# A change to a kernel

A Trainium2 kernel in raw Bass. Each change is traced through the code before it is run; then its result is given, and at the end why.

## The inputs

From the reference program:

~~~python
kernel_name = 'mk_conv_preact_d1_conv_nchw256_f8da57'
_drawn_inputs = setup_inputs
def setup_inputs(seed: int = 0):
    np.random.seed(seed)
    _w = jnp.asarray
    def _rec_inputs():
        import jax
        import jax.numpy as jnp
        _gk = jax.random.key(seed)
        x = 7.22e-05 + 1 * jax.random.normal(jax.random.fold_in(_gk, 1), (8, 256, 64, 64), jnp.float32)
        return x
    x = _rec_inputs()
    def _L0_conv_setup():
        import jax, jax.numpy as jnp
        import numpy as np
        H = 8
        DK = 64
        L = 64
        BN_EPS = 1e-05
        def calc_reindexing_tensor(l, Lr):
            x = jnp.arange(l)[:, None, None]
            i = jnp.arange(l)[None, :, None]
            r = jnp.arange(-(Lr - 1), Lr)[None, None, :]
            return ((i - x == r) & (jnp.abs(i - x) <= Lr)).astype(jnp.float32)
        key = jax.random.key(seed)
        ks = jax.random.split(key, 6)
        b, c, x, y = (8, 256, 64, 64)
        dim_hidden = H * DK
        return {'img': jax.random.normal(ks[0], (b, c, x, y), jnp.float32), 'w_qkv': jax.random.normal(ks[1], (dim_hidden * 3, c), jnp.float32) * 0.02, 'w_out': jax.random.normal(ks[2], (c, dim_hidden), jnp.float32) * 0.02, 'b_out': jnp.zeros((c,), jnp.float32), 'rel_rows': jax.random.normal(ks[3], (2 * L - 1, DK), jnp.float32), 'rel_columns': jax.random.normal(ks[4], (2 * L - 1, DK), jnp.float32), 'bn_gamma': jnp.ones((DK,), jnp.float32), 'bn_beta': jnp.zeros((DK,), jnp.float32)}
    _L0_conv_all = _L0_conv_setup()
    _L0_conv_in = {k: v for k, v in _L0_conv_all.items() if k in ('w_qkv', 'w_out', 'b_out', 'rel_rows', 'rel_columns', 'bn_gamma', 'bn_beta', )}
    del _L0_conv_all
    return {
        "x": x,
        "L0_conv_w_qkv": _L0_conv_in["w_qkv"],
        "L0_conv_w_out": _L0_conv_in["w_out"],
        "L0_conv_b_out": _L0_conv_in["b_out"],
        "L0_conv_rel_rows": _L0_conv_in["rel_rows"],
        "L0_conv_rel_columns": _L0_conv_in["rel_columns"],
        "L0_conv_bn_gamma": _L0_conv_in["bn_gamma"],
        "L0_conv_bn_beta": _L0_conv_in["bn_beta"],
    }
def setup_inputs(seed=0):
    import zlib
    import numpy as np
    out = dict(_drawn_inputs(seed))
    spreads = {'L0_conv_b_out': (0.0, 0.8), 'L0_conv_bn_gamma': (1.0, 0.2), 'L0_conv_bn_beta': (0.0, 0.1)}
    factors = {}
    for name, (base, spread) in spreads.items():
        noise = np.random.default_rng([zlib.crc32(name.encode()), seed]).standard_normal(out[name].shape)
        drawn = base * np.exp(spread * noise) if base else spread * noise
        out[name] = jnp.asarray(drawn.astype(out[name].dtype))
    for name, factor in factors.items():
        out[name] = (out[name] * factor).astype(out[name].dtype)
    return out
~~~

## The kernel

This version passes the check below. Parts that the changes do not touch are left out, as marked.

~~~python
from contextlib import ExitStack
import concourse.bass as bass
from concourse import mybir
F32 = mybir.dt.float32
F16 = mybir.dt.float16
ALU = mybir.AluOpType
ACT = mybir.ActivationFunctionType
AX = mybir.AxisListType
P = 128
GN_EPS = 1e-5
BN_EPS = 1e-5
TINY = 1e-30
# ... lines 13 to 17 left out
XB = 2
def attention_kernel(nc, x, w_qkv_t, w_out_t, b_out, rel_rows_t, rel_cols_t, gamma, beta,
                     ident_in, group_in, parity_in, out):
    NB, C, H, W = x.shape
    CC = C // P
    DK = rel_rows_t.shape[0]
    HID = w_out_t.shape[0]
    HP = HID // P
    PIX = H * W
    HALF = W // 2
    NT = NB * HP
    NREL = 2 * W - 1
    assert DK == 64 and H == 64 and W == 64 and CC == 2 and HP == 4
    x_chunks = x.rearrange("b (c p) h w -> b c p (h w)", p=P)
    out_chunks = out.rearrange("b (c p) h w -> b c p (h w)", p=P)
    q_dram = nc.dram_tensor("q_scratch", (NT, 2, DK, 2, 2, H * HALF), F16, kind="Internal").ap()
    y_dram = nc.dram_tensor("y_scratch", (NT, 2, HALF, 2, DK, H), F32, kind="Internal").ap()
    c_dram = nc.dram_tensor("ctx_scratch", (NT, P, DK), F32, kind="Internal").ap()
    TERMS = ((0, 0), (0, 1), (1, 0))
    KV, Q, SX, YH = 16, 8, 8, 8
    def turn_of(first=False, final=False):
        order = [("kv", 0, i) for i in range(KV)] if first else []
        for hp in range(HP):
            for i in range(Q):
                order.append(("q", hp, i))
                if i % 2 == 1 and not (first and hp == 0):
                    order += [("yh", hp - 1, i - 1), ("yh", hp - 1, i)]
            if final and hp == HP - 1:
                order += [("sx", hp, i) for i in range(SX)] + [("yh", hp, i) for i in range(YH)]
            elif hp == HP - 1 or (first and hp == 0):
# ... lines 48 to 53 left out
    first_turn, loop_turn, final_turn = turn_of(first=True), turn_of(), turn_of(final=True)
# ... lines 55 to 59 left out
        kind, hp, i = key
        order = final_turn if isinstance(b, int) and b == NB - 1 else loop_turn
# ... lines 62 to 64 left out
    with ExitStack() as top:
# ... lines 66 to 69 left out
        def sem(name, c=top):
            return c.enter_context(nc.semaphore(name))
        bank = ps("bank", [P, BANKS2, BANK])
        CTX, SMALL = BANKS, BANKS + 1
        ctx_ps, small_ps, gn_ps = bank[:, CTX, :], bank[:, SMALL, 0:2 * P], bank[:, SMALL, 2 * P:2 * P + 4]
        scale_all = sb("scale_all", [P, 4], F32)
        inv_all = sb("inv_all", [P, 4], F32)
        factors = sb("factors", [P, 4], F32)
        rc_both = sb("rc_both", [P, P], F16)
        rc_rest = sb("rc_rest", [P, P], F16)
# ... lines 80 to 89 stand in the diff
        bias = sb("bias", [P, CC], F32)
        gam = sb("gam", [P, 1], F32)
        bet = sb("bet", [P, 1], F32)
        x_f = sb("x_f", [P, CC, PIX], F32)
        y_in = [sem(f"y_in{k}") for k in range(2)]
        p1 = ExitStack()
        w_hi = sb("w_hi", [P, CC, 3 * HID], F16, p1)
        w_lo = sb("w_lo", [P, CC, 3 * HID], F16, p1)
        rr_hi = sb("rr_hi", [P, 2 * P], F16, p1)
        rr_lo = sb("rr_lo", [P, 2 * P], F16, p1)
# ... lines 100 to 102 left out
        with ExitStack() as st, nc.Block() as block:
# ... lines 104 to 116 left out
            def _(sp):
# ... lines 118 to 125 left out
                for c in range(CC):
                    sp.dma_start(x_f[:, c, :], x_chunks[0, c]).then_inc(x_in, 16)
                for g in range(2):
                    half = slice(g * 64, g * 64 + 64)
# ... lines 130 to 143 left out
            def _(dve):
# ... lines 145 to 152 left out
                for g in range(2):
                    s = slice(g * 64, g * 64 + 64)
                    dve.tensor_copy(rr_f[s, g * P:g * P + NREL], rel_in[s, 0, :]).then_inc(s_zero, 1)
                dve.wait_ge(s_zero, 4)
                for n, t in enumerate((w_f[:, :, :], rr_f[:, :], rel_in[:, 1, :], wo_f[:, :, :])):
# ... lines 158 to 170 left out
                for k, (src, hi, lo) in enumerate(((w_f[:, :, :], w_hi[:, :, :], w_lo[:, :, :]),
                                                   (rr_f[:, :], rr_hi[:, :], rr_lo[:, :]))):
                    dve.wait_ge(s_hi, k + 1)
                    dve.scalar_tensor_tensor(lo, src, inv_all[:, k:k + 1], hi,
# ... lines 175 to 180 left out
            def _(act):
                act.wait_ge(s_sc, 2)
                for k, (src, hi) in enumerate(((w_f[:, :, :], w_hi[:, :, :]), (rr_f[:, :], rr_hi[:, :]),
                                               (rel_in[:, 1, :], rc_both[:, 0:NREL]))):
                    act.activation(hi, src, ACT.Copy, scale=inv_all[:, k:k + 1]).then_inc(s_hi, 1)
        with p1, nc.Block() as block:
            x_hi = sb("x_hi", [P, CC, 2, H, HALF], F16, p1)
            x_lo = sb("x_lo", [P, CC, 2, H, HALF], F16, p1)
# ... lines 189 to 194 left out
            q_hi = sb("q_hi", [P, 2, H // XB, HALF, XB], F16, p1)
            q_lo = sb("q_lo", [P, 2, H // XB, HALF, XB], F16, p1)
            sx_hi = sb("sx_hi", [P, 2 * HALF, H], F16, p1)
            sx_lo = sb("sx_lo", [P, 2 * HALF, H], F16, p1)
            yst = sb("yst", [P, YST, 8, H], F32, p1)
            k_max = sb("k_max", [P, 8, P], F32, p1)
            ybn = sb("ybn", [P, HP, YH, 6], F32, p1)
# ... lines 202 to 214 left out
            filled = sem("filled", p1)
            hi_done = sem("hi_done", p1)
            freed = sem("freed", p1)
# ... lines 218 to 222 left out
            x_hi_b = sem("x_hi_b", p1)
            x_lo_done = sem("x_lo_done", p1)
# ... lines 225 to 234 left out
            ctx_out = sem("ctx_out", p1)
            ctx_st = sem("ctx_st", p1)
            q_st = sem("q_st", p1)
            y_st = [sem(f"y_st{s}", p1) for s in range(YST)]
            y_stats = sem("y_stats", p1)
            yh_begun = sem("yh_begun", p1)
            init = sem("init", p1)
            NXC = 4
            XC = PIX // NXC
            XR = H // NXC
            NBN = 16 + 1 + 2 + 2 + 1 + 4 + 2
            def evacuated(b, key):
                return at(b, key) + (BANKS + 1)
            def bank_of(order, n):
                return (n - SHIFT if order is first_turn else n) % BANKS
            def bank_free(order, n):
                if order is first_turn or n >= BANKS:
                    return 1
                tail = NF % BANKS
                return 1 + BANKS - (tail if n < tail else tail + BANKS)
            def chain(order, n):
                start = [(h, n - order.index(("q", h, 0))) for h in range(HP)]
                return [(h, j) for h, j in start if 0 <= j < 24]
            TURN_MAX, COLUMN_MAX, SPREAD_MAX, COPY_MAX = 4, 5, 7, 8
            SHIFT_AT = {9: 0, 11: 1, 13: 2, 15: 3}
            EXP_AT = {11: 0, 13: 1, 15: 2, 17: 3}
            P_HI_AT = {13: 0, 15: 1, 17: 2, 19: 3}
            P_LO_AT = {17: 0, 19: 1, 21: 2, 23: 3}
            def x_piece(c, j):
                return x_f[:, c, j * XC:j * XC + XC].rearrange("p (x g y) -> p g x y", g=2, y=HALF)
            def turns(eng, turn):
                turn(0, first_turn)
                for b in range(1, NB - 1):
                    turn(b, loop_turn)
                turn(NB - 1, final_turn)
            xh_kv = [t[:, :, :, :, :].rearrange("p c g x y -> p c y (g x)") for t in (x_hi, x_lo)]
            w_kv = [t[:, :, HID:3 * HID].rearrange("p c (t n) -> p c t n", t=2) for t in (w_hi, w_lo)]
            @block.sync
            def _(sp):
# ... lines 274 to 280 stand in the diff
                def store_y(b, hp, i):
                    sp.wait_ge(freed, evacuated(b, ("yh", hp, i)))
                    k, g = i // 2, i % 2
                    sp.dma_start(y_dram[b * HP + hp, g, 8 * k:8 * k + 8].rearrange("y h e x -> (h e) y x"),
                                 yst[:, i % YST, :, :]).then_inc(y_st[i % YST], 16)
                def store_context(t):
                    sp.wait_ge(ctx_out, t * 3 + 4)
                    sp.dma_start(c_dram[t], cst[:, :]).then_inc(ctx_st, 16)
                def turn(b, order):
                    if order is not final_turn:
                        sp.wait_ge(x_lo_done, (b + 1) * (CC * NXC))
                        load_x(b + 1)
                    else:
                        sp.wait_ge(x_lo_done, NB * (CC * NXC))
                        for k in range(YST):
                            sp.wait_ge(y_st[k], 16 * (1 + 2 * YH // YST))
                        load_y(sp, 0, 0)
# ... lines 298 to 323 stand in the diff
                sp.wait_ge(x_in, 16 * CC * NB)
            @block.tensor
            def _(pe):
                def pairs(outs, lhs, rhs, first, last, **kw):
                    for n, (a, m) in enumerate(TERMS):
                        mm = pe.matmul(outs, lhs[a], rhs[m], start=first and n == 0,
                                       stop=last and n == 2, **kw)
                    return mm
                def gn_groups(nth):
                    pe.wait_ge(bn_done, nth * NBN + 21)
                    pe.matmul(gn_ps[:, 0:4], group[:, :], mv[:, :, :].rearrange("p c k -> p (c k)"),
                              start=True, stop=True).then_inc(gn_sum, 1)
                pe.sem_inc(ctx_done, 1)
                gn_groups(0)
                def context_piece(b, hp, piece):
# ... lines 339 to 343 left out
                    for y2 in range(4 * piece, 4 * piece + 4):
                        for k, (a, m) in enumerate(TERMS):
# ... lines 346 to 350 left out
                def turn(b, order):
                    for n, (kind, hp, i) in enumerate(order):
                        N = at(b, (kind, hp, i))
                        r = bank_of(order, n)
                        pe.wait_ge(freed, N + bank_free(order, n))
                        if kind == "kv":
                            if hp % HP == 0 and i == 0:
                                image = b + hp // HP
                                pe.wait_ge(x_lo_done, (image + 1) * (CC * NXC))
                            for j in range(2):
                                y2, c0 = 2 * i + j, (hp % HP) * P
                                for c in range(CC):
                                    mm = pairs(bank[:, r, j * 256:j * 256 + 256],
                                               [s[:, c, y2] for s in xh_kv],
# ... lines 365 to 371 stand in the diff
                                        ww = (w_hi, w_lo)[a][:, c, hp * P + h2 * 64:hp * P + h2 * 64 + 64]
                                        mm = pe.matmul(bank[g * 64:g * 64 + 64, r, :], ww,
                                                       (x_hi, x_lo)[m][:, c, g, x0:x0 + 16, :],
# ... lines 375 to 381 stand in the diff
                                    for g in range(2):
                                        mm = pe.matmul(bank[g * 64:g * 64 + 64, r, j * 64:j * 64 + 64],
                                                       (rr_hi, rr_lo)[a][:, g * P + H - 1 - xx:g * P + H - 1 - xx + 64],
                                                       (q_hi, q_lo)[m][:, :, xx // XB, :, xx % XB],
                                                       start=k == 0, stop=k == 2)
                        elif i % 2 == 0:
                            if i == 0:
                                pe.wait_ge(freed, evacuated(b, ("sx", hp, SX - 1)))
                            pe.wait_ge(freed, N + 1 + bank_free(order, n + 1))
                            pe.sem_inc(yh_begun, 1)
                            banks = (r, bank_of(order, n + 1))
                            for j in range(8):
                                y2 = 4 * i + j
                                for k, (a, m) in enumerate(TERMS):
                                    for g in range(2):
                                        half = slice(g * 64, g * 64 + 64)
                                        for h2 in range(2):
                                            own = slice(h2 * 64, h2 * 64 + 64)
                                            mm = pe.matmul(bank[own, banks[g], j * 64:j * 64 + 64],
                                                           (v_hi, v_lo)[a][half, hp % 2, y2, own],
                                                           (sx_hi, sx_lo)[m][half, h2 * HALF + y2, :],
                                                           start=k == 0, stop=k == 2)
                                        if j == 7 and k == 2 and g == 0:
                                            mm.then_inc(filled, 1)
                        if kind != "yh" or i % 2 == 0:
                            mm.then_inc(filled, 1)
                        for h, j in chain(order, n):
                            t = b * HP + h
                            if j < 8 and j % 2 == 1 and not (order is first_turn and h == 0):
                                context_piece(b, h - 1, j - 1)
                                context_piece(b, h - 1, j)
                            if j == TURN_MAX:
                                if order is first_turn and h == 0:
                                    pe.wait_ge(bn_done, 22)
                                if h == 3 and order is not final_turn:
# ... lines 417 to 419 left out
                            if j == SPREAD_MAX:
                                pe.wait_ge(max_done, t * 3 + 2)
                                if h == 2 and order is not final_turn:
# ... lines 423 to 430 left out
            def _(act):
                def split_x(nth, piece):
                    act.wait_ge(x_norm, nth * 8 + piece * CC + 1)
                    act.activation(x_hi[:, 0, :, piece * XR:piece * XR + XR, :], x_piece(0, piece),
                                   ACT.Copy).then_inc(x_hi_a, 1)
                for piece in range(NXC):
                    split_x(0, piece)
                act.wait_ge(init, 4)
                def turn(b, order):
                    for n, (kind, hp, i) in enumerate(order):
                        t = b * HP + hp
                        r = bank_of(order, n)
                        src = bank[:, r, :]
# ... lines 444 to 450 stand in the diff
                        if kind == "kv":
                            v = src.rearrange("p (j t n) -> p j t n", j=2, t=2)
                            act.activation(k_f[:, hp % 2, 2 * i:2 * i + 2, :], v[:, :, 0, :], ACT.Copy)
# ... lines 454 to 460 stand in the diff
                        elif kind == "sx":
                            act.activation(sx_hi[:, :, 8 * i:8 * i + 8], src.rearrange("p (x h) -> p h x", x=8),
                                           ACT.Copy).then_inc(hi_done, 1)
                        else:
                            act.activation(yst[:, i % YST, :, :].rearrange("p y x -> p (y x)"), src,
                                           ACT.Copy).then_inc(hi_done, 1)
                        for h, j in chain(order, n):
                            c = (b * HP + h) * 4
                            if j in EXP_AT:
                                c4 = EXP_AT[j]
# ... lines 471 to 473 left out
                            if j in P_HI_AT:
# ... lines 475 to 477 left out
                                s = slice(8 * c4, 8 * c4 + 8)
                                act.activation(p_hi[:, s, :], k_f[:, h % 2, s, :], ACT.Copy).then_inc(p_hi_done, 1)
                        if kind == "q" and hp == HP - 1 and i % 2 == 1 and order is not final_turn:
                            split_x(b + 1, i // 2)
                turns(act, turn)
            def context_out(dve, t):
# ... lines 484 to 487 left out
                for g in range(2):
                    s = slice(g * 64, g * 64 + 64)
# ... lines 490 to 492 left out
            def _(dve):
# ... lines 494 to 497 left out
                dve.sem_inc(freed, BANKS)
                dve.sem_inc(ctx_out, 1)
                def image_stats(b, hp):
                    n = (b if hp > 0 else b - 1) * 4
                    dve.wait_ge(freed, evacuated(b, ("yh", hp, YH - 1)))
# ... lines 503 to 509 left out
                def gn_stats(nth, k):
# ... lines 511 to 513 left out
                    dve.bn_stats(bn6[:, c, j, :], x_f[:, c, j * 512:j * 512 + 512]).then_inc(bn_done, 1)
# ... lines 515 to 542 left out
                def gn_apply(nth, k):
# ... lines 544 to 546 left out
                    s = x_f[:, c, j * XC:j * XC + XC]
                    dve.tensor_scalar(s, s, rstd[:, c:c + 1], nbias[:, c:c + 1],
                                      ALU.mult, ALU.add).then_inc(x_norm, 1)
                def split_x(nth, j):
                    s = slice(j * XR, j * XR + XR)
# ... lines 552 to 565 left out
                def turn(b, order):
                    for n, (kind, hp, i) in enumerate(order):
                        t = b * HP + hp
                        src = bank[:, bank_of(order, n), :]
                        dve.wait_ge(hi_done, at(b, (kind, hp, i)) + 1)
                        if kind == "kv":
                            v = src.rearrange("p (j t n) -> p j t n", j=2, t=2)
                            dve.tensor_tensor(v_lo[:, hp % 2, 2 * i:2 * i + 2, 0:P], v[:, :, 1, :],
                                              v_hi[:, hp % 2, 2 * i:2 * i + 2, 0:P], ALU.subtract).then_inc(freed, 1)
                            if i % 8 == 7:
# ... lines 576 to 579 left out
                                elif not (order is first_turn and hp == 0):
# ... lines 581 to 587 left out
                                dve.wait_ge(kmax_step, t * 6 + j * 3 + 3)
                                dve.tensor_tensor(kmax[:, :] if j == 0 else m[:, 0, :], m[:, 0, :], m[:, 1, :],
                                                  ALU.max).then_inc(kmax_done, 1)
                            if i == KV - 1:
                                dve.wait_ge(kmax_done, t * 3 + 2)
                                dve.tensor_tensor(kmax[:, :], kmax[:, :], k_max[:, 0, :], ALU.max).then_inc(kmax_done, 1)
                            if hp in (1, 2) and i >= 8 and order is not final_turn:
                                gn_stats(b + 1, (hp - 1) * 8 + (i - 8))
                            if hp == 3 and i >= 8 and order is not final_turn:
                                if i == 8:
# ... lines 598 to 604 stand in the diff
                        elif kind == "sx":
                            s = slice(8 * i, 8 * i + 8)
                            dve.tensor_tensor(sx_lo[:, :, s], src.rearrange("p (x h) -> p h x", x=8), sx_hi[:, :, s],
                                              ALU.subtract).then_inc(freed, 1)
                        else:
                            if i == 0 and hp % HP == 0 and not (order is first_turn):
                                dve.wait_ge(y_stats, b * 4)
                            dve.bn_stats(ybn[:, hp % HP, i, :], src).then_inc(freed, 1)
                            if hp % HP == HP - 1 and i == YH - 1:
                                image_stats(b, hp)
                        for h, j in chain(order, n):
# ... lines 616 to 627 left out
                            if j == 9 and not (order is first_turn and h == 0):
                                context_out(dve, b * HP + (h - 1))
                            if (h, j) == (2, 1) and order is not final_turn:
                                gn_channels(b + 1)
                            if (h, j) == (2, 10) and order is not final_turn:
                                gn_scale(b + 1)
                        if kind == "yh" and hp == HP - 2 and i % 2 == 1 and order is not final_turn:
                            split_x(b + 1, i // 2)
                    if order is final_turn:
# ... lines 637 to 639 left out
            def _(pool):
                def split_x(nth, j):
                    pool.wait_ge(x_hi_b, nth * NXC + (j + 1))
                    s = slice(j * XR, j * XR + XR)
# ... lines 644 to 657 left out
                def split_p(t, slot, j):
                    pool.wait_ge(p_hi_done, t * 4 + (j + 1))
                    s = slice(8 * j, 8 * j + 8)
                    pool.tensor_tensor(p_lo[:, s, :], k_f[:, slot, s, :], p_hi[:, s, :],
                                       ALU.subtract).then_inc((p_lo_a, p_lo_b)[j // 2], 1)
                def turn(b, order):
                    for n, (kind, hp, i) in enumerate(order):
                        if (kind, hp, i) == ("yh", 1, YH - 1) and order is not final_turn:
# ... lines 666 to 668 left out
                                shift(b * HP + h, h % 2, SHIFT_AT[j])
                            if j in P_LO_AT:
                                split_p(b * HP + h, h % 2, P_LO_AT[j])
                        if kind == "yh" and hp == HP - 2 and i % 2 == 1 and order is not final_turn:
                            split_x(b + 1, i // 2)
                turns(pool, turn)
        SY, RO, PR = 8, 8, CC * 8
        SY_BEFORE = (0, 2, 5, 8)
        def turn2_of(first=False, final=False):
            order = [("sy", 0, i) for i in range(SY)] if first else []
# ... lines 679 to 688 stand in the diff
                    order += [("ro", hp, i), ("ro", hp, i + 1)]
                    if final and hp == HP - 1 and i >= 2:
                        order += [("pr", 0, CC * (i - 2) + u) for u in range(2 * CC)]
            return order + ([("pr", 0, u) for u in range(PR - 2 * CC, PR)] if final else [])
        first_turn2, loop_turn2, final_turn2 = turn2_of(first=True), turn2_of(), turn2_of(final=True)
        NF2 = len(loop_turn2)
        SHIFT2 = len(first_turn2) - NF2
        assert NF2 % BANKS2 == 0
        def at2(b, key):
            if isinstance(b, int) and b == 0:
                return first_turn2.index(key)
            kind, hp, i = key
            order = final_turn2 if isinstance(b, int) and b == NB - 1 else loop_turn2
            if kind == "sy" and hp == 0:
                return b * NF2 + (SHIFT2 + loop_turn2.index((kind, HP, i)) - NF2)
            return b * NF2 + (SHIFT2 + order.index(key))
        def evacuated2(b, key):
            return at2(b, key) + (BANKS2 + 1)
        def bank_of2(order, n):
            return (n if order is first_turn2 else n + SHIFT2) % BANKS2
        def turns2(eng, turn):
            turn(0, first_turn2)
# ... lines 711 to 714 left out
        XY = H // YC
        XA = XY // YB
        XS = 8
        DVE_NORM = (3,)
        FIRST_SPLITS = {("sy", 5): (0,), ("sy", 7): (1,), ("ro", 1): (2, 3)}
        with ExitStack() as p2, nc.Block() as block:
            q2 = sb("q2", [P, 2, 2, 2, H // XB, HALF, XB], F16, p2)
            y_f = x_f[:, :, :].rearrange("p s (e x) -> p s e x", x=H)
            yb_hi = sb("yb_hi", [P, H // YB, DK, YB], F16, p2)
            yb_lo = sb("yb_lo", [P, H // YB, DK, YB], F16, p2)
            sy_hi = sb("sy_hi", [P, 2, H, W], F16, p2)
            sy_lo = sb("sy_lo", [P, 2, H, W], F16, p2)
# ... lines 727 to 733 left out
            x_res = sb("x_res", [P, XS, BANK], F32, p2)
# ... lines 735 to 742 left out
            filled = sem("filled2", p2)
            hi_done = sem("hi_done2", p2)
            freed = sem("freed2", p2)
# ... lines 746 to 752 left out
            x_in = [sem(f"xr_in{s}", p2) for s in range(XS)]
# ... lines 754 to 759 left out
            out_st = [sem(f"out_st{s}", p2) for s in range(XS)]
            w_split = sem("w_split", p2)
            @block.sync
            def _(sp):
                def load_q(b, hp, c):
                    x0 = c * XY
                    for part in range(2):
                        rows = slice(part * 64, part * 64 + 64)
                        sp.dma_start(q2[rows, hp % 2, :, :, x0 // XB:(x0 + XY) // XB, :, :].rearrange("p h g a y x -> p (h g) (a y x)"),
                                     q_dram[b * HP + hp].rearrange("l d h g n -> l d (h g) n")
                                     [part, :, :, x0 * HALF:(x0 + XY) * HALF]).then_inc(q_in[hp % 2], 16)
                def load_context(b, hp):
                    for part in range(2):
                        sp.dma_start(c_f[part * 64:part * 64 + 64, :, :],
                                     c_dram[b * HP + hp].rearrange("(h d) e -> d h e", h=2)).then_inc(c_in, 16)
                def load_residual(b, image, u):
                    m, nn = u % CC, u // CC
                    sp.wait_ge(out_st[u % XS], b * (PR // XS * 16) + (image * (PR // XS) + u // XS + 1) * 16)
                    sp.dma_start(x_res[:, u % XS, :], x_chunks[b + image, m][:, nn * BANK:(nn + 1) * BANK]
                                 ).then_inc(x_in[u % XS], 16)
                for s in range(XS):
                    sp.sem_inc(out_st[s], 16)
                for c in range(YC):
                    load_q(0, 0, c)
                load_context(0, 0)
                for c in range(YC):
                    load_q(0, 1, c)
                sp.wait_ge(cb_lo_done, 1)
# ... lines 788 to 819 stand in the diff
                turns2(sp, turn)
                for s in range(XS):
                    sp.wait_ge(out_st[s], 16 * (NB * PR // XS + 1))
            @block.tensor
            def _(pe):
                pe.wait_ge(init, 1)
                pe.matmul(small_ps[:, 0:2], fold[:, :, :].rearrange("p g e -> p (g e)"), acc[:, :],
                          start=True, stop=True).then_inc(stat_ps, 1)
                pe.wait_ge(stat, 9)
                pe.matmul(small_ps[:, P:2 * P], ones[:, :], st[:, :, :].rearrange("p s e -> p (s e)"),
                          start=True, stop=True).then_inc(stat_ps, 1)
                def turn(b, order):
                    for n, (kind, hp, i) in enumerate(order):
                        t = b * HP + hp
                        r = bank_of2(order, n)
                        pe.wait_ge(freed, at2(b, (kind, hp, i)) + 1)
                        if order is first_turn2 and r == SMALL and n < BANKS2:
                            pe.wait_ge(stat, 10)
                        if kind == "sy":
                            if i == 0:
                                pe.wait_ge(q_in[hp % 2], (b * 2 + (hp // 2 + 1)) * (32 * YC))
                            for j in range(8):
                                y = 8 * i + j
                                for k, table in enumerate((rc_both, rc_rest)):
# ... lines 844 to 848 left out
                        elif kind == "ro":
                            if i == 0:
                                pe.wait_ge(cb_lo_done, t + 1)
                                pe.wait_ge(freed, evacuated2(b, ("sy", hp, SY - 1)))
# ... lines 853 to 855 left out
                            pe.wait_ge(freed, at2(b, (kind, hp, i)) + 2)
# ... lines 857 to 866 left out
                            def relative(swap):
                                for j in range(8):
                                    for k, (a, m) in enumerate(TERMS):
                                        for h in (swap, 1 - swap):
                                            own = slice(h * 64, h * 64 + 64)
# ... lines 872 to 876 left out
                                            if swap == 1 and j == 7 and k == 2:
                                                mm.then_inc(filled, 1)
# ... lines 879 to 883 left out
                        else:
                            m, nn = i % CC, i // CC
                            if order is first_turn2 and i == 0:
                                pe.wait_ge(w_split, 3)
                            if hp == 0 and m == 0:
                                pe.wait_ge(freed, evacuated2(b, ("ro", HP - 1, nn)))
                            if hp == -1 and m == 0:
                                pe.wait_ge(freed, b * NF2 + (SHIFT2 + loop_turn2.index(("ro", HP - 1, nn)) - NF2 + BANKS2 + 1))
                            for h in range(HP):
                                for k, (a, mo) in enumerate(TERMS):
# ... lines 894 to 896 left out
                        mm.then_inc(filled, 1)
                turns2(pe, turn)
            @block.scalar
            def _(act):
# ... lines 901 to 903 left out
                def split_piece(t, hp, c):
# ... lines 905 to 908 left out
                    act.activation(yb_hi[:, c * XA:(c + 1) * XA, :, :],
                                   y_f[:, hp % 2, :, c * XY:(c + 1) * XY].rearrange("p e (a x) -> p a e x", x=YB),
                                   ACT.Copy).then_inc(yb_hi_done, 1)
                def store(b, image, u):
                    m, nn = u % CC, u // CC
                    act.wait_ge(freed, evacuated2(b, ("pr", image, u)))
                    act.dma_start(out_chunks[b + image, m][:, nn * BANK:(nn + 1) * BANK],
                                  x_res[:, u % XS, :]).then_inc(out_st[u % XS], 16)
                split_context(0, 0)
                LATER = 3
                def turn(b, order):
                    for n, (kind, hp, i) in enumerate(order):
                        t = b * HP + hp
                        src = bank[:, bank_of2(order, n), :]
                        if kind == "pr":
                            act.wait_ge(x_in[i % XS], b * (PR // XS * 16) + (hp * (PR // XS) + i // XS + 1) * 16)
                            act.activation(x_res[:, i % XS, :], x_res[:, i % XS, :], ACT.Identity,
                                           bias=bias[:, i % CC:i % CC + 1]).then_inc(hi_done, 1)
                        else:
                            act.wait_ge(filled, at2(b, (kind, hp, i)) + 1)
                        if kind == "sy":
                            act.activation(sy_hi[:, hp % 2, :, 8 * i:8 * i + 8],
                                           src.rearrange("p (y x) -> p x y", y=8), ACT.Copy).then_inc(hi_done, 1)
                            if hp == 0 and (kind, i) in FIRST_SPLITS:
                                split_piece(0, 0, FIRST_SPLITS[kind, i][0])
                        elif kind == "ro":
                            act.activation(o_hi[:, hp, i * BANK:(i + 1) * BANK], src, ACT.Copy).then_inc(hi_done, 1)
                            if order is not final_turn2 or hp + 1 < HP:
                                if i == 0:
                                    split_context(t + 1, hp + 1)
                                if order is first_turn2 and hp == 0:
# ... lines 940 to 943 left out
                        if n >= LATER and order[n - LATER][0] == "pr":
                            store(b, order[n - LATER][1], order[n - LATER][2])
                    if order is final_turn2:
                        for u in range(PR - LATER, PR):
# ... lines 948 to 950 left out
            def _(dve):
                dve.memset(cb_rest[64:128, :, :, :], 0.0).then_inc(init, 1)
                dve.sem_inc(freed, BANKS2)
# ... lines 954 to 971 left out
                dve.tensor_scalar(st[:, 0, :], fold[:, 0, :], mul[:, 0:1], None, ALU.mult).then_inc(stat, 1)
                dve.wait_ge(stat, 7)
                dve.tensor_scalar(st[:, 1, :], fold[:, 0, :], nadd[:, 0:1], -1.0, ALU.mult, ALU.mult).then_inc(stat, 1)
                dve.wait_ge(stat_ps, 2)
                dve.tensor_scalar(y_norm_by[:, :, :].rearrange("p s e -> p (s e)"), small_ps[:, P:2 * P], 0.5, None,
                                  ALU.mult).then_inc(stat, 1)
                def split_context(t, hp):
                    dve.wait_ge(cb_hi_done, t + 1)
                    dve.tensor_tensor(cb_rest[0:64, hp % 2, :, :], c_f[0:64, :, :], cb_both[0:64, hp % 2, :, :],
                                      ALU.subtract).then_inc(cb_lo_done, 1)
# ... lines 982 to 988 stand in the diff
                    dve.tensor_tensor(yy, yy, y_add[:, :].unsqueeze(2).to_broadcast([P, DK, XY]),
                                      ALU.add).then_inc(y_norm_b, 1)
                def split_piece(t, hp, c):
                    dve.wait_ge(yb_hi_done, t * YC + (c + 1))
                    s = slice(c * XA, (c + 1) * XA)
                    dve.tensor_tensor(yb_lo[:, s, :, :],
                                      y_f[:, hp % 2, :, c * XY:(c + 1) * XY].rearrange("p e (a x) -> p a e x", x=YB),
                                      yb_hi[:, s, :, :], ALU.subtract).then_inc(yb_lo_done, 1)
                split_context(0, 0)
                def turn(b, order):
                    for n, (kind, hp, i) in enumerate(order):
                        t = b * HP + hp
                        dve.wait_ge(hi_done, at2(b, (kind, hp, i)) + 1)
                        src = bank[:, bank_of2(order, n), :]
                        if kind == "sy":
                            s = slice(8 * i, 8 * i + 8)
                            dve.tensor_tensor(sy_lo[:, hp % 2, :, s], src.rearrange("p (y x) -> p x y", y=8),
                                              sy_hi[:, hp % 2, :, s], ALU.subtract).then_inc(freed, 1)
# ... lines 1007 to 1010 left out
                        elif kind == "ro":
                            s = slice(i * BANK, (i + 1) * BANK)
                            dve.tensor_tensor(o_lo[:, hp, s], src, o_hi[:, hp, s], ALU.subtract).then_inc(freed, 1)
                            if order is not final_turn2 or hp + 1 < HP:
                                if i == 0:
                                    split_context(t + 1, hp + 1)
                                if order is first_turn2 and hp == 0:
# ... lines 1018 to 1021 left out
                            if order is first_turn2 and hp == 0 and i == RO - 1:
# ... lines 1023 to 1028 left out
                                dve.tensor_tensor(wo_lo[:, :, :], wo_f[:, :, :], wo_hi[:, :, :],
                                                  ALU.subtract).then_inc(w_split, 1)
                        else:
                            dve.wait_ge(filled, at2(b, (kind, hp, i)) + 1)
                            dve.scalar_tensor_tensor(x_res[:, i % XS, :], src, factors[:, 2:3],
                                                     x_res[:, i % XS, :], ALU.mult, ALU.add).then_inc(freed, 1)
                turns2(dve, turn)
            @block.gpsimd
            def _(pool):
                pool.wait_ge(stat, 5)
                pool.tensor_tensor(var[:, :], var[:, :], minus_half[:, 0:1], ALU.pow).then_inc(root, 1)
# ... lines 1040 to 1046 stand in the diff
                                           ALU.mult).then_inc(y_norm, 1)
                        pool.wait_ge(y_norm, t * (2 * YC) + (2 * c + 1))
                        pool.tensor_tensor(yy, yy, y_add[:, :].unsqueeze(2).to_broadcast([P, DK, XY]),
                                           ALU.add).then_inc(y_norm, 1)
                normalise(0, 0, range(DVE_NORM[0]))
                pool.wait_ge(y_norm, 2 * DVE_NORM[0])
                pool.sem_inc(y_norm, 2 * len(DVE_NORM))
                for hp in range(1, HP):
                    normalise(0, hp, range(YC))
                for b in range(1, NB):
# ... lines 1057 to 1083 left out
~~~

## The check

Each version is built for the chip and then run in the instruction-level simulator with its race detector on. The run must end, and the outputs must be finite and agree with the reference within bounds. A version can fail by a data race, a semaphore race, a deadlock, NaN or inf, wrong values, a read of memory that it has not written, or a refusal by the build. The simulator fills memory that was never written with NaN and refuses most reads of bytes that still belong to an earlier tile. The race detector takes semaphore waits and drains, with what follows from them, as order. Queue order serves between TensorE's matmuls and transposes, except in the row-tile case below; on another engine it does not order a compute instruction's write after an earlier compute instruction's read, whatever the distance. It also counts as data races, when nothing orders them, two engines on one PSUM bank and 32-partition quadrant, reads included; two matmuls from different row tiles of one tiling mode into one bank and quadrant; and two Pool instructions in which different Q7 cores both read or both write the same 16 partitions, the cores being counted from each operand's start partition. A wait on an engine's compute instruction covers its earlier compute instructions. Most reads of SBUF or PSUM bytes last written under another tensor's name are refused, padding included.

## Change 1, to the kernel above

~~~diff
--- before.py
+++ after.py
@@ -80,10 +80,11 @@
         ones = sb("ones", [P, P], F32)
         parity = sb("parity", [P, 2], F32)
         minus_half = sb("minus_half", [P, DK], F32)
-        def load_y(sp, b, hp):
-            y_f = x_f[:, hp % 2, :]
-            for h in range(2):
-                sp.dma_start(y_f[h * 64:h * 64 + 64, :], y_dram[b * HP + hp].rearrange("g y h e x -> h (g y) (e x)")[h]
+        def load_y(sp, b, hp, pieces=range(8)):
+            y_f = x_f[:, hp % 2, :].rearrange("p (e x) -> p e x", x=H)
+            for k in pieces:
+                h, e = k % 2, slice(k // 2 * 16, k // 2 * 16 + 16)
+                sp.dma_start(y_f[h * 64:h * 64 + 64, e, :], y_dram[b * HP + hp].rearrange("g y h e x -> h (g y) e x")[h][:, e, :]
                              ).then_inc(y_in[hp % 2], 16)
         acc = sb("acc", [P, 2], F32)
         fold = sb("fold", [P, 2, DK], F32)
@@ -274,7 +275,7 @@
                 def load_x(index):
                     for c in range(CC):
                         sp.dma_start(x_f[:, c, :], x_chunks[index, c]).then_inc(x_in, 16)
-                sp.sem_inc(q_st, 64)
+                sp.sem_inc(q_st, 128)
                 sp.sem_inc(ctx_st, 16)
                 for s in range(YST):
                     sp.sem_inc(y_st[s], 16)
@@ -298,26 +299,31 @@
                         load_y(sp, 0, 1)
                     for hp in range(HP):
                         before = order is not first_turn or hp > 0
+                        def store_q(h2):
+                            sp.wait_ge(freed, evacuated(b, ("q", hp, 4 * h2 + 3)))
+                            for part, src in enumerate((q_hi, q_lo)):
+                                for g in range(2):
+                                    sp.dma_start(q_dram[b * HP + hp].rearrange("l d h g n -> l g h d n")[part, g, h2],
+                                                 src[g * 64:g * 64 + 64, h2, :, :, :].rearrange("p a y x -> p (a y x)")
+                                                 ).then_inc(q_st, 16)
+                        def store_ys(*which):
+                            for i in which:
+                                if before:
+                                    store_y(b, hp - 1, i)
+                        store_ys(0, 1)
+                        store_q(0)
+                        store_ys(2, 3)
                         if before:
-                            for i in range(4):
-                                store_y(b, hp - 1, i)
                             store_context(b * HP + (hp - 1))
-                            for i in range(4, YH - 1):
-                                store_y(b, hp - 1, i)
-                        sp.wait_ge(freed, evacuated(b, ("q", hp, Q - 1)))
-                        for part, src in enumerate((q_hi, q_lo)):
-                            for g in range(2):
-                                sp.dma_start(q_dram[b * HP + hp].rearrange("l d h g n -> l g d h n")[part, g],
-                                             src[g * 64:g * 64 + 64, :, :, :, :].rearrange("p h a y x -> p h (a y x)")
-                                             ).then_inc(q_st, 16)
-                        if before:
-                            store_y(b, hp - 1, YH - 1)
+                        store_ys(4, 5)
+                        store_q(1)
+                        store_ys(6, 7)
                     if order is final_turn:
                         for i in range(YH):
                             store_y(b, HP - 1, i)
                         store_context(b * HP + (HP - 1))
                 turns(sp, turn)
-                sp.wait_ge(q_st, 64 * (NT + 1))
+                sp.wait_ge(q_st, 128 * (NT + 1))
                 sp.wait_ge(ctx_st, 16 * (NT + 1))
                 for s in range(YST):
                     sp.wait_ge(y_st[s], 16 * (NT * YH // YST + 1))
@@ -365,7 +371,7 @@
                                                [s[:, c, :, c0:c0 + P] for s in w_kv],
                                                c == 0, c == CC - 1)
                         elif kind == "q":
-                            x0, h2 = (i // 2) * 16, i % 2
+                            x0, h2 = (i % 4) * 16, i // 4
                             for c in range(CC):
                                 for k, (a, m) in enumerate(TERMS):
                                     for g in range(2):
@@ -375,7 +381,7 @@
                                                        start=(c == 0 and k == 0), stop=(c == CC - 1 and k == 2))
                         elif kind == "sx":
                             if i % 2 == 0:
-                                pe.wait_ge(freed, evacuated(b, ("q", hp, i + 1)))
+                                pe.wait_ge(freed, evacuated(b, ("q", hp, 4 + i // 2)))
                             for j in range(8):
                                 xx = 8 * i + j
                                 for k, (a, m) in enumerate(TERMS):
@@ -444,7 +450,7 @@
                         if kind == "kv" and i % 4 == 0 and not (order is first_turn and hp < 2):
                             act.wait_ge((p_lo_a, p_lo_b)[i // 8], t * 2 + (i // 4 % 2 - 3))
                         if kind == "q" and i == 0:
-                            act.wait_ge(q_st, t * 64 + 64)
+                            act.wait_ge(q_st, t * 128 + 128)
                         if kind == "yh":
                             act.wait_ge(y_st[i % YST], (t * (YH // YST) + (i // YST + 1)) * 16)
                         act.wait_ge(filled, at(b, (kind, hp, i)) + 1)
@@ -454,7 +460,7 @@
                             act.activation(v_hi[:, hp % 2, 2 * i:2 * i + 2, 0:P], v[:, :, 1, :],
                                            ACT.Copy).then_inc(hi_done, 1)
                         elif kind == "q":
-                            x0, h2 = (i // 2) * 16, i % 2
+                            x0, h2 = (i % 4) * 16, i // 4
                             act.activation(q_hi[:, h2, x0 // XB:(x0 + 16) // XB, :, :],
                                            src.rearrange("p (a x y) -> p a y x", x=XB, y=HALF),
                                            ACT.Copy).then_inc(hi_done, 1)
@@ -598,7 +604,7 @@
                                     gn_bias(b + 1)
                                 gn_apply(b + 1, i - 8)
                         elif kind == "q":
-                            x0, h2 = (i // 2) * 16, i % 2
+                            x0, h2 = (i % 4) * 16, i // 4
                             own = slice(x0 // XB, (x0 + 16) // XB)
                             dve.tensor_tensor(q_lo[:, h2, own, :, :], src.rearrange("p (a x y) -> p a y x", x=XB, y=HALF),
                                               q_hi[:, h2, own, :, :], ALU.subtract).then_inc(freed, 1)
@@ -679,10 +685,10 @@
             for hp in range(HP):
                 done = 0
                 for i in range(0, RO, 2):
-                    if hp == 0 and not first and i < RO // 2:
-                        order += [("pr", -1, CC * (i + RO // 2) + u) for u in range(2 * CC)]
-                    if hp == HP - 1 and not final and i >= RO // 2:
-                        order += [("pr", 0, CC * (i - RO // 2) + u) for u in range(2 * CC)]
+                    if hp == 0 and not first and i in (2, 6):
+                        order += [("pr", -1, (4 if i == 2 else 6) * CC + u) for u in range(2 * CC)]
+                    if hp == HP - 1 and not final and i in (2, 6):
+                        order += [("pr", 0, (0 if i == 2 else 2 * CC) + u) for u in range(2 * CC)]
                     if not (final and hp == HP - 1):
                         order += [("sy", hp + 1, j) for j in range(done, SY_BEFORE[i // 2])]
                         done = SY_BEFORE[i // 2]
@@ -788,32 +794,34 @@
                 load_context(0, 1)
                 sp.dma_start(wo_f, w_out_t.rearrange("(a p) n -> p a n", p=P)).then_inc(w_in, 16)
                 sp.wait_ge(yb_lo_done, YC)
-                load_y(sp, 0, 2)
+                load_y(sp, 0, 2, range(2))
                 def turn(b, order):
                     for hp in range(HP):
                         more = order is not final_turn2 or hp + 2 < HP
                         for i in range(RO):
-                            if hp == 0 and i < 2 and order is not first_turn2:
-                                for m in range(CC):
-                                    load_residual(b, -1, PR - 4 + CC * i + m)
+                            if i % 2 == 1:
+                                sp.wait_ge(filled, at2(b, ("ro", hp, i)) + 1)
                             if i % 2 == 1 and more:
-                                c = i // 2
-                                sp.wait_ge(filled, at2(b, ("ro", hp, i)) + 1)
-                                load_q(b, hp + 2, c)
+                                load_q(b, hp + 2, i // 2)
+                                if i < 7:
+                                    load_y(sp, b, hp + 2, range(i + 1, i + 3))
                             if i == RO - 1 and (order is not final_turn2 or hp + 3 < HP):
                                 sp.wait_ge(yb_lo_done, (b * HP + (hp + 2)) * YC)
-                                load_y(sp, b, hp + 3)
+                                load_y(sp, b, hp + 3, range(2))
                             if i == 1 and more:
                                 sp.wait_ge(cb_lo_done, b * HP + (hp + 2))
                                 load_context(b, hp + 2)
-                            if hp == HP - 2 and i == 5:
-                                if order is first_turn2:
+                            if hp == HP - 2 and i % 2 == 1:
+                                if order is first_turn2 and i == 1:
                                     sp.wait_ge(w_split, 3)
-                                for u in range(XS):
+                                for u in range(i - 1, i + 1):
                                     load_residual(b, 0, u)
                             if hp == HP - 1 and i == RO - 1 and order is not final_turn2:
-                                for u in range(XS, PR - 4):
+                                for u in range(XS, XS + 4):
                                     load_residual(b, 0, u)
+                            if hp == 0 and i == 1 and order is not first_turn2:
+                                for u in range(XS + 4, PR):
+                                    load_residual(b, -1, u)
                     if order is final_turn2:
                         for u in range(XS, PR):
                             load_residual(b, 0, u)
@@ -982,7 +990,7 @@
                 def normalise_first(c):
                     yy = y_f[:, 0, :, c * XY:(c + 1) * XY]
                     dve.wait_ge(stat, 10)
-                    dve.wait_ge(y_in[0], 32)
+                    dve.wait_ge(y_in[0], 128)
                     dve.tensor_tensor(yy, yy, y_mul[:, :].unsqueeze(2).to_broadcast([P, DK, XY]),
                                       ALU.mult).then_inc(y_norm_b, 1)
                     dve.wait_ge(y_norm_b, 2 * (c - DVE_NORM[0]) + 1)
@@ -1040,7 +1048,7 @@
                 pool.wait_ge(stat, 10)
                 def normalise(b, hp, pieces):
                     t = b * HP + hp
-                    pool.wait_ge(y_in[hp % 2], (b * 2 + (hp // 2 + 1)) * 32)
+                    pool.wait_ge(y_in[hp % 2], (b * 2 + (hp // 2 + 1)) * 128)
                     for c in pieces:
                         yy = y_f[:, hp % 2, :, c * XY:(c + 1) * XY]
                         pool.tensor_tensor(yy, yy, y_mul[:, :].unsqueeze(2).to_broadcast([P, DK, XY]),
~~~

### Trace

1. Hunks in order.
 - `load_y`: eight pieces (half `h`, 16-wide `e` slice), 16 each on `y_in`, into `x_f[:, hp % 2]`.
 - `q_st` seed goes from 64 to 128.
 - Phase 1 sync: `store_q(h2)` is split per `h2`; `store_ys` are interleaved; final wait is 128*(NT+1).
 - TensorE, ScalarE and VectorE "q": `x0, h2` become `(i % 4) * 16, i // 4`.
 - "sx" wait becomes `("q", hp, 4 + i // 2)`.
 - ScalarE `q_st` wait becomes `t * 128 + 128`.
 - `turn2_of`: the `pr` groups move to i = 2 and 6.
 - Phase 2 sync: `load_y` pieces, `filled` waits and `load_residual` move.
 - `y_in` waits go from 32 to 128 per load.

2. `load_y` shapes. The source `y_dram[t]` is (g 2, y 32, h 2, e 64, x 64). View "h (g y) e x" merges g and y, since g's stride is 32 y strides. `[h][:, e, :]` is [64, 16, 64]; the destination `y_f[h*64.., e, :]` has the same shape. k = 0..7 gives h = 0,1,0,1.. and e = 0,0,16,16,32,32,48,48, so every element is written once. Each partition's run is 16*64*4 = 4096 bytes, so the descriptor count is small. Total 8*16 = 128, which agrees with the new waits.

3. q mapping. Old i gave x0 = (i//2)*16 and h2 = i%2; new i = 0..3 covers h2 = 0 and 4..7 covers h2 = 1. The three engines use the same formula, so bank contents, `q_hi` and `q_lo` agree. Does `sx` read rows not yet evacuated? sx 0 and 1 read xx 0..15, from q 0 (h2 0) and q 4 (h2 1); the wait names q 4. sx 6 and 7 read xx 48..63, and sx 6 waits for q 7. `freed` is incremented by VectorE in item order, so q 4's count implies q 0's. Covered.

4. `store_q`. View "l g h d n"[part, g, h2] is [64, 2048]; the source `src[g*64.., h2]` flattened "(a y x)" is 32*32*2 = 2048. The layout in DRAM is unchanged. `store_q(0)` waits for q 3, `store_q(1)` for q 7; a VectorE increment follows its `hi_done` wait, so both `q_hi` and `q_lo` are written. Per t there are 2 halves * 2 parts * 2 g = 8 DMAs = 128.

5. Reuse of `q_hi`. ScalarE at q 0 of t waits for 128t+128 = seed 128 plus all t earlier tiles. t=0: 128, the seed. t=1: 256, needing tile 0's eight. t=31: 4096. DMAs of t cannot help the wait for t, because `store_q(0)` of t needs q 3, which is later than the wait. No partial count can meet it. End: 128*33 = 4224, the seed plus 32 tiles.

6. Can the new sync order block phase 1? Engine order in an hp is q0 q1 yh0 yh1 q2 q3 yh2 yh3 q4 q5 yh4 yh5 q6 q7 yh6 yh7. Sync order is stores 0,1; q half 0 (after q3); stores 2,3; context; 4,5; q half 1 (after q7); 6,7. Context comes from VectorE at chain j == 9, which is q5. The store waits therefore follow the engine order. `YST` stands in left-out lines, so small values are tried. With two slots, yh4 needs store 2, issued before the context wait, and that wait ends at q5, before yh4. yh6 needs store 4, which waits only for yh4. With four slots there is more room. q 0 of the next hp needs `store_q(1)`, which depends on q7. No cycle. In the first turn at hp 0, `before` is false and only the q stores run.

7. `load_y` coverage in phase 2. Tile (0,2): pieces 0,1 before the turns, then at hp 0, i=1: 2,3; i=3: 4,5; i=5: 6,7. Tile (0,3): `range(2)` at hp 0 i=7, the rest at hp 1. At hp 3 i=7 `load_y(b, 6)` starts image b+1 hp 2, and the next turn's hp 0 finishes it. Final turn: hp 0 and hp 1 have `more`; hp 1 i=7 does not start a fifth. All loads total 128.

8. Who guards the slot for late pieces? The pieces of hp+2 go to slot hp%2, last read by the split of hp. At hp-1, i=7, sync waited for `yb_lo_done` >= (b*HP+hp+1)*YC, which covers hp's splits; before the first turn the wait is `YC`. Late pieces are later on the same queue. Both split reads precede `yb_lo_done` (VectorE waits `yb_hi_done`). Safe.

9. `y_in` counts. Slot 0's first wait is 128; the next load's pieces start after `yb_lo_done` YC, which needs that normalise to have passed. The second wait is 256, needing all eight pieces. Is tile hp+2's normalise delayed into a cycle? Its last pieces need ro(hp,5) filled, while its split comes after those of hp+1, and sync's own wait at hp, i=7 concerns only tile hp+1, loaded a whole hp earlier. The split lines within "ro" are left out, but this dependency runs forward only.

10. `turn2_of`. Non-first hp 0: i=2 gives pr(-1) 8..11, i=6 gives 12..15. Non-final hp 3: i=2 gives 0..3, i=6 gives 4..7. The sets and counts are the old ones, so NF2 is unchanged and first minus loop is +8 sy −8 pr = 0. The ro pairs stay adjacent. ("ro", 3, nn) has index shift 0 between first and loop lists, so the `hp == -1` wait remains exact.

11. `o_hi` overwritten too early? pr nn reads columns nn*512 of the o buffers. pr(-1) nn 4,5 precedes ro(0,2); nn 6,7 sits before ro(0,6). ro(0,4) writes columns for nn 4, after pr 8..11. ro(0,6) writes for nn 6, after pr 12..15. ScalarE waits `filled` of the ro item, a TensorE increment after those reads; VectorE then waits `hi_done`. This is the narrowest margin, but it holds. In the other direction, pr(0) nn 0,1 at hp 3 i=2 follows ro(3,0..1) and waits `evacuated2` of them; nn 2,3 at i=6 follows ro(3,2..3).

12. Residuals. u 0..7 at hp 2, i = 1,3,5,7 in pairs; the wait 32b+16 needs the previous image's u 8..15 stored, which were emitted in hp 0. The `w_split` wait stands before the first one. u 8..11 at hp 3 i=7 needs 32b+32, the stores of pr 0..3 (emitted at i=2). u 12..15 at the next hp 0, i=1 needs 32b: 16 + 32(b-1) + 16, the stores of pr 4..7, which are issued within three items (three sy follow them). Their use is at i=6, after ro(0,1), so sync arrives first. u 8..11 is used at hp 0 i=2, later than before. In the final turn u 8..15 are loaded after ro(3,7) is filled, and pr 8 comes after that ro. No cycle.

13. New `filled` waits at hp 2 and 3 of the final turn use keys present in `final_turn2`, and nothing in those ro items waits for later sync work. The Trainium skill's DMA page makes only the full completion count mean landed data; each changed wait names a full count.

14. Weighing. No fault follows from printed lines. The riskiest new access is pr(-1) 12..15 reading `o_hi` next to ro(0,6); it is closed by `order += [("ro", hp, i), ("ro", hp, i + 1)]` standing after the pr items, together with ScalarE's `filled` wait. What remains is left-out lines. The forecast is a pass.

Verdict before the run: it passes the check (chance of passing: 87 in 100).

### Result

The version failed with a data race.

~~~text
RaceCondition: Single-core race (core 0)
READ(x_lo) without proper synchronization with prior op WRITE(x_lo) which is Pool instruction #39, but this READ is only synchronized with Pool instructions through #38.
Prior Instruction I-48278 :  PL TensorTensor wait:S[x_hi_b]>=5 out=[dt.float16@x_lo_set+4096:[[8192, 128], [2048, 2], [1, 512]]] in=[dt.float32@x_f_set+4096:[[8192, 128], [32, 2], [64, 16], [1, 32]], dt.float16@x_hi_set+4096:[[8192, 128], [2048, 2], [1, 512]]] op=AluOpType.subtract  update:S[x_lo_done]++1
Current Instruction I-4803 :  PE Matmult out=[dt.float32@bank_set+1024:[[4096, 64], [1, 512]]] in=[dt.float16@x_lo_set+4096:[[8192, 128], [1, 512]], dt.float16@w_hi_set+1984:[[3072, 128], [1, 64]]] start_tensor_calc=False stop_tensor_calc=False tile_size=(128, 64) tile_position=(0, 0) 
~~~

## Trying a fix

The write is Pool's `split_x` of image 1, piece 0: its `x_hi_b` >= 5 is 1 * `NXC` + 1. Offset 4096 is chunk 1, rows 0 to 15 of `x_lo`. The matmul reads those rows; its `w_hi` offset 1984 is 1536 + 448, so `hp` 3, `h2` 1. Under `x0, h2 = (i % 4) * 16, i // 4` that is q 4 of image 0. The old mapping finished piece j at q 2j + 1, and the splits still follow it: ScalarE splits after q 1, VectorE and Pool after yh 1, before q 4. Image 0's rows are thus overwritten while still needed. Step 3 checked readers of `q_hi`, not the source rows. Piece j must now wait for q 4 + j. The same slip stands on ScalarE, VectorE and Pool. Moving the splits keeps the half-by-half q stores; restoring the old q order would lose them.

~~~diff
--- before.py
+++ after.py
@@ -484,6 +484,6 @@
                                 s = slice(8 * c4, 8 * c4 + 8)
                                 act.activation(p_hi[:, s, :], k_f[:, h % 2, s, :], ACT.Copy).then_inc(p_hi_done, 1)
-                        if kind == "q" and hp == HP - 1 and i % 2 == 1 and order is not final_turn:
-                            split_x(b + 1, i // 2)
+                        if kind == "q" and hp == HP - 1 and i >= 4 and order is not final_turn:
+                            split_x(b + 1, i - 4)
                 turns(act, turn)
             def context_out(dve, t):
@@ -638,6 +638,6 @@
                             if (h, j) == (2, 10) and order is not final_turn:
                                 gn_scale(b + 1)
-                        if kind == "yh" and hp == HP - 2 and i % 2 == 1 and order is not final_turn:
-                            split_x(b + 1, i // 2)
+                        if kind == "yh" and hp == HP - 2 and i >= 4 and order is not final_turn:
+                            split_x(b + 1, i - 4)
                     if order is final_turn:
                         context_out(dve, b * HP + (HP - 1))
@@ -676,6 +676,6 @@
                             if j in P_LO_AT:
                                 split_p(b * HP + h, h % 2, P_LO_AT[j])
-                        if kind == "yh" and hp == HP - 2 and i % 2 == 1 and order is not final_turn:
-                            split_x(b + 1, i // 2)
+                        if kind == "yh" and hp == HP - 2 and i >= 4 and order is not final_turn:
+                            split_x(b + 1, i - 4)
                 turns(pool, turn)
         SY, RO, PR = 8, 8, CC * 8
~~~

ScalarE splits piece j only after `filled` of q 4 + j. VectorE splits it after yh 4 + j, which comes later in the order, and Pool follows through `x_hi_b`. Each engine still does four pieces in order, so the counts stay. The last pieces come at yh 7, as before, ahead of the next image's kv wait. New risks are a circular wait with Pool's shifts, for which none is found, and another fault in phase 2 that the race hid. A pass is likely. Chance of passing: 85 in 100.

The patched version passed the check.

The pass confirms that splitting piece j of the next image after q 4 + j, and after yh 4 + j on VectorE and Pool, removes the race and ends without deadlock; no hunk was run alone, and the patched version was not run on a chip. It cures the fault and keeps the change whole. Pieces 0 to 2 are split later than before. That Pool follows VectorE through `x_hi_b` rests on left-out lines of `split_x`, since the line that raises that semaphore is not printed. The other place to mend is the q mapping at `hp == HP - 1`.

## Why change 1 failed

An input slice may be refilled only after its last reader. The rule comes from the code and the message. TensorE's wait for `x_lo_done`, at the "kv" item with `hp % HP == 0 and i == 0`, only puts reads after the splits; the reads of the q items are kept ahead of the refill by the place of the splits behind the splitting engines' own waits (`filled` on ScalarE, `hi_done` on VectorE, `x_hi_b` on Pool). Before the change the pairing did: q 2k and q 2k + 1 used the same 16 rows, and each split followed that pair. A chip would be harmed: image 0's queries use image 1's rows, and a wait in TensorE for the splits alone would keep the wrong values.

The trace in hindsight. Step 3 went wrong. It checked what the remapped q items write ("`q_hi` and `q_lo` agree") and the "sx" readers, but not what they read. No step visited `(x_hi, x_lo)[m][:, c, g, x0:x0 + 16, :]` together with `if kind == "q" and hp == HP - 1 and i % 2 == 1 and order is not final_turn:`. It was taken for granted that x stays put through all eight q items.

Step 6 wrote down the order of the q and yh items, but used it for the stores only. Following hp = 3 through that list, with the splits put in, shows the fault.

Step 14's "No fault follows from printed lines" is therefore false, and its riskiest access was the wrong one. The counts in steps 2, 5, 7 and 12 stand.

To carry over. When a change permutes which item handles which slice, find the last item that reads each input slice and check every refill keyed to an item index, such as `split_x(b + 1, i // 2)`, against that new last reader.
